# A change to a kernel

A Trainium2 kernel in raw Bass. Each change is traced through the code before it is run; then its result is given, and at the end why.

## The inputs

From the reference program:

~~~python
kernel_name = 'mk_adj_resnorm_d2_adj_64_948a06'
~~~

The reference program's inputs, by name, type and shape:

~~~text
x: float32 [128, 128, 64]
adj: float32 [128, 128, 128]
L0_gnn_W1: float32 [128, 192]
L0_gnn_b1: float32 [192]
L0_gnn_W2: float32 [192, 64]
L0_gnn_b2: float32 [64]
L1_gnn_W1: float32 [64, 64]
L1_gnn_b1: float32 [64]
L1_gnn_W2: float32 [64, 64]
L1_gnn_b2: float32 [64]
L1_gnn_W_ih: float32 [192, 64]
L1_gnn_b_ih: float32 [192]
L1_gnn_W_hh: float32 [192, 64]
L1_gnn_b_hh: float32 [192]
~~~

## The kernel

This version passes the check below. Parts that the changes do not touch are left out, as marked.

~~~python
from contextlib import ExitStack
import numpy as np
import concourse.bass as bass
from concourse import mybir
F32 = mybir.dt.float32
BF16 = mybir.dt.bfloat16
F16 = mybir.dt.float16
I32 = mybir.dt.int32
I16 = mybir.dt.int16
U16 = mybir.dt.uint16
F8 = mybir.dt.float8e5
ALU = mybir.AluOpType
ACT = mybir.ActivationFunctionType
AX = mybir.AxisListType
NB = 128
N = 128
F = 64
H = 192
GB = 8
NG = NB // GB
PG = GB // 2
NQ = NB // 4
# ... lines 23 to 26 left out
EPS = 1e-5
# ... lines 28 to 59 left out
MAIN = (
    "cb mask ct cm nv n12 nvc ss ve od wm vl sx sy xr gt y gxw sxw gyp syp sol s4 fso wv bp gbs flag fsum "
    "rn off rt gov xt vpr vm nn seed gx gy sw sov o0 xg m1 m2 msg gate yt "
    "xh s2 q8 am ao xe vh nnc ini so sqx sqy xgc m1c m2c msc sig tanh cn "
    "ms ml hh hl x1h x1l lnx lny ones hn in xgl bhl ov xl im clr powx powy gd h "
    "br bb da db dc dd dw dg dT0 dT1 dT2 dT3 dN0 dN1 dW0 dW1 dW2 dV0 dV1 dV2 out"
).split()
DENSE = (
    "nd mk sm gx gu gn ua st o0 xg m1 m2 msg gate yt "
    "stc xr sqx sqy xgc m1c m2c msc sig tanh "
    "hn in gt y lnx lny powx powy gd h dA dT0 dX0 out"
# ... lines 71 to 74 left out
    before = i[:, None] <= i[None, :]
# ... lines 76 to 88 left out
def unit(u):
    g = min(u, NG - 1)
    c = slice(0, GB) if u < NG - 1 else slice(PG * (u - g), PG * (u - g) + PG)
    return g, c, slice(c.start * F, c.stop * F), g
def late(u):
    return u >= NG - 1
def gate(u):
    return [4 * u + k for k in ((1, 2, 3, 4) if u < NG else (2, 4, 1, 3))]
# ... lines 97 to 100 left out
    def wait_ge(self, sem, value):
        if value > self.met.get(sem.name, 0):
            self.engine.wait_ge(sem, value)
            self.met[sem.name] = value
class Banks:
# ... lines 106 to 109 left out
    def spare(self, n=1):
        while len(self.held) > 2 - n:
            yield
    def take(self, n=1):
        b = min(x for x in (6, 7) if x not in self.held)
        if n == 1 and self.turn % 2 and not self.held:
            b = 7
        self.turn += 1
        self.held += range(b, b + n)
        return b, [gate for i in range(n) for gate in self.gates[b + i]]
    def give(self, b, name, value, n=1):
        for k in range(b, b + n):
            self.held.remove(k)
            self.gates[k] = [(name, value)]
def follow(order, stages):
    def do(stage, *args):
        if stage in stages:
            stages[stage](*args)
# ... lines 128 to 131 left out
def build(nc, adj, adjt, xt, xn, w1, w1bt, b1, w2, b2, w1g, b1g, w2g, b2g, wih, bih, whh, bhh, cst, out):
    ctx = ExitStack()
    with ctx:
# ... lines 135 to 193 left out
        S2 = sb("S2", [128, NG])
# ... lines 195 to 215 left out
        S4 = sb("S4", [128, NQ])
        XR = [sb(f"XR{i}", [128, GB, F]) for i in range(2)]
        X1 = sb("X1", [128, GB, F])
        st = sb("st", [128, 5, GB])
# ... lines 220 to 225 left out
        S3 = sb("S3", [128, NG])
# ... lines 227 to 252 left out
        def layer1_steps(do, bank, u):
            def step(name, *args):
                do(name, u, *args)
            step("squares1", 0)
            yield
            step("squares1", 1)
            step("power1")
            yield
            step("scale1", 0)
            yield
            step("scale1", 1)
            step("split_x1")
            yield
            for k, (name, sem) in enumerate((("xg", "xgc"), ("m1", "m1c"), ("m2", "m2c"), ("msg", "msc"))):
                yield from bank.spare()
                here = bank.take()
                step(name, *here)
                bank.give(here[0], sem, u + 1)
# ... lines 271 to 274 left out
                if u == NG and k:
                    step(*(("gate_h", 0), ("gate_h", 1), ("gate_hn",))[k - 1], k - 1, [("sy", 9 * NQ)])
                yield
            if u == NG:
                step("gate_i", 0, 0, [])
                step("gt", 2, [])
                step("gate_in", 3, [("sy", 9 * NQ)])
                step("gt_in", 3, [])
                step("gate_i", 1, 1, [])
            for k in range(2 if u < NG else 0):
                yield from bank.spare()
                here = bank.take()
# ... lines 287 to 289 left out
                bank.give(here[0], "sig", 2 * u + k + 1)
                yield
            if u < NG:
                yield from bank.spare()
                here = bank.take()
                step("gate_hn", *here)
                if not late(u):
                    bank.give(here[0], "hn", u + 1)
                yield
                step("gt", *here)
                if late(u):
                    bank.give(here[0], "gt", 2 * u + 1)
                yield
                yield from bank.spare()
                here = bank.take()
                step("gate_in", *here)
                if not late(u):
                    bank.give(here[0], "in", u + 1)
                yield
                step("gt_in", *here)
                if late(u):
                    bank.give(here[0], "gt", 2 * u + 2)
# ... lines 312 to 314 left out
            step("gd")
# ... lines 316 to 318 left out
            if u < NG - 1:
                step("split_h")
                yield
            yield from bank.spare()
            here = bank.take()
# ... lines 324 to 326 left out
            if not late(u):
                step("y", *here)
                bank.give(here[0], "y", u + 1)
                yield
            step("squares2", 0, *here)
            yield
            step("squares2", 1, *here)
            step("power2")
# ... lines 335 to 338 left out
            if late(u):
                bank.give(here[0], "lny", 2 * u + 2)
# ... lines 341 to 345 left out
        def main_order(do):
            bank = Banks()
            def ranks(g):
                do("mask", g)
                yield
                for q in (2 * g, 2 * g + 1):
                    yield from bank.spare()
                    here = bank.take()
                    do("rank_n", q, *here)
                    bank.give(here[0], "q8", q + 1)
# ... lines 356 to 360 left out
                yield from bank.spare()
                here = bank.take()
                do("off", g, *here)
                bank.give(here[0], "ve", g + 1)
            def table(q):
                yield from bank.spare()
                here = bank.take()
                do("rank_t", q, *here)
                bank.give(here[0], "am", q + 1)
                yield
                yield from bank.spare()
                here = bank.take()
                do("rank_ov", q, *here)
                bank.give(here[0], "ao", q + 1)
# ... lines 375 to 377 left out
            def turns(q):
                for k in range(2):
                    yield from bank.spare()
                    here = bank.take()
                    do("x_turn", q, k, *here)
                    bank.give(here[0], "xe", 2 * q + k + 1)
                    yield
            def prep(q):
                yield from bank.spare()
                here = bank.take()
                do("ov", q, *here)
                bank.give(here[0], "ov", q + 1)
                yield
                if q:
                    yield from table(q)
                    yield from turns(q)
                    for k in range(2):
                        yield from bank.spare()
                        here = bank.take()
                        do("v", q, k, *here)
                        yield
                        do("v_low", q, k, *here)
                        bank.give(here[0], "vl", 2 * q + k + 1)
                        yield
                else:
                    yield from turns(q)
                    yield from table(q)
                    yield from bank.spare(2)
                    both = bank.take(), bank.take()
                    for k in range(2):
                        do("v", q, k, *both[k])
                    yield
                    for k in range(2):
                        do("v_low", q, k, *both[k])
                        bank.give(both[k][0], "vl", 2 * q + k + 1)
                    yield
                do("v_out", q)
                yield from bank.spare()
                here = bank.take()
                do("surplus", q, *here)
                bank.give(here[0], "nnc", q + 1)
                yield
            def tail(q):
                yield from bank.spare()
                here = bank.take()
                do("s_ov", q, *here)
                bank.give(here[0], "s4", q + 1)
                yield
                yield from bank.spare()
                here = bank.take()
                do("out0_a", q, *here)
                yield
                do("out0_b", q, *here)
                yield
# ... lines 432 to 437 stand in the diff
            do("load", 1)
            do("consts")
            do("parts")
            finish(ranks(0))
            do("wide_w")
            link = dict.fromkeys("prtnde", iter(()))
            link["p"] = prep(0)
            for _ in range(6):
                next(link["p"])
            do("fold")
            finish(link["p"])
            link["r"] = ranks(1)
            do("dgen", 0, 0)
            do("dgen", 0, 1)
            do("clear", 0)
            for t in range(NQ + 1):
                link["t"] = tail(t - 2) if t > 1 else iter(())
                if t % 2 == 0:
                    link["e"], link["d"] = link["d"], link["n"]
                elif t > 2:
                    link["n"] = layer1_steps(do, bank, t // 2 - 1)
                if t + 1 < NQ:
                    link["p"] = prep(t + 1)
                if t % 2 and t // 2 + 2 < NG:
                    link["r"] = ranks(t // 2 + 2)
                if t == NQ:
                    link["n"] = layer1_steps(do, bank, NG - 1)
                order = FIRST if t == 0 else ORDER[t % 2] if t < NQ - 1 else LAST[t - NQ + 1]
                def between(codes):
                    for c in codes:
                        if c in "01":
                            do("dgen", t + 1, int(c))
                        elif c in "234":
                            do("dgen", t, int(c))
                        elif c == "s":
                            do("seeds", t)
                        elif c == "w":
                            do("switch", t)
                        elif c == "c":
                            do("clear", t + 1)
                        elif c == "l":
                            if t // 2 + 2 < NG:
                                do("load", t // 2 + 2)
                        else:
                            next(link[c], 0)
                between(order[0])
# ... lines 484 to 491 stand in the diff
                    between(order[2 * n])
                if t < 2:
                    do(("weights1", "bias")[t])
# ... lines 495 to 509 stand in the diff
            do("mask", 0)
            for p in range(PG):
                _, gates = bank.take(2)
                do("products", p, gates)
                bank.give(6, "ua", p + 1, 2)
                for m in range(64 * p, 64 * p + 64):
                    do("source", p, m)
                here = bank.take()
                do("stp", p, *here)
                bank.give(here[0], "stc", p + 1)
                here = bank.take()
                do("out0", p, *here)
                bank.give(here[0], "gx", p + 1)
            finish(layer1_steps(do, bank, 0))
        def tensor_layer1(e, pe, s):
            def of_x(o, k, u, w, **flags):
                if s is dense or late(u):
                    return e.matmul(o, BH[:, k - 1, :] if k else BD1[:], XGf[u % 2][:, w], start=True, **flags)
                pe.wait_ge(s["bhl"], 2)
                e.matmul(o, HH[:, k, :], XGh[:, w], start=True, stop=False)
                e.matmul(o, HL[:, k, :], XGh[:, w], start=False, stop=False)
                pe.wait_ge(s["xgl"], u + 1)
                return e.matmul(o, HH[:, k, :], XGl[:, w], start=False, **flags)
            def of_ms(o, k, u, w, **flags):
                if s is dense or late(u):
                    return e.matmul(o, BI[:, k, :], MSf[:, w], stop=True, **flags)
                e.matmul(o, IHL[:, 0, k, :], MSh[:, w], stop=False, **flags)
                e.matmul(o, IHL[:, 1, k, :], MSh[:, w], start=False, stop=False)
                pe.wait_ge(s["ml"], u + 1)
                return e.matmul(o, IHL[:, 0, k, :], MSl[:, w], start=False, stop=True)
            def xg(u, b, gates):
                g, c, w, p = unit(u)
                pe.wait_ge(s["dc"], 16)
                pe.wait_ge(s["lnx"], 2 * u + 2)
                for name, v in gates:
                    pe.wait_ge(s[name], v)
                main_unit = s is main and not late(u)
                if main_unit:
                    pe.wait_ge(s["cb"], 1)
                    pe.wait_ge(s["x1l"], u + 1)
                for k in range(c.start, c.stop, 2):
                    o = PS[:, b, F * k:F * k + 128]
                    if main_unit:
                        e.matmul(o, SQ[:, k:k + 2, :].rearrange("p a n -> p (a n)"), idh[:], start=True, stop=False)
                        last = e.matmul(o, X1l[:, k:k + 2, :].rearrange("p a n -> p (a n)"), idh[:], start=False, stop=True)
                    else:
                        last = e.transpose(o, X1[:, k:k + 2, :].rearrange("p a n -> p (a n)"), ident)
                last.then_inc(s["xg"], 1)
            def m1(u, b, gates):
                g, c, w, p = unit(u)
# ... lines 560 to 564 left out
            def m2(u, b, gates):
                g, c, w, p = unit(u)
# ... lines 567 to 574 left out
            def msg(u, b, gates):
                g, c, w, p = unit(u)
# ... lines 577 to 585 left out
            def gate_h(u, k, b, gates):
                g, c, w, p = unit(u)
# ... lines 588 to 590 left out
            def gate_i(u, k, b, gates):
                g, c, w, p = unit(u)
                pe.wait_ge(s["msc"], u + 1)
                of_ms(PS[:, b, w], k, u, w, start=False).then_inc(s["gate"], 1)
            def gate_hn(u, b, gates):
                g, c, w, p = unit(u)
# ... lines 597 to 599 left out
            def gate_in(u, b, gates):
                g, c, w, p = unit(u)
# ... lines 602 to 604 left out
            def yt(u, h, b, gates):
                g, c, w, p = unit(u)
                main_unit = s is main and not late(u)
# ... lines 608 to 624 left out
        def tensor_main(e):
# ... lines 626 to 766 left out
            def round_b(q, n):
# ... lines 768 to 773 left out
                elif q == NQ - 1:
# ... lines 775 to 778 left out
                if q == NQ - 1:
# ... lines 780 to 822 left out
            def fsum(b, gates):
                pe.wait_ge(s["flag"], 2)
# ... lines 825 to 829 left out
                last.then_inc(s["fsum"], 1)
            follow(main_order, {"rank_n": rank_n, "off": off, "ov": ov, "rank_t": rank_t, "rank_ov": rank_ov, "x_turn": x_turn,
                                "v": v, "v_low": v_low, "surplus": surplus, "seeds": seeds, "round_a": round_a, "round_b": round_b,
                                "s_ov": s_ov, "out0_a": out0_a, "out0_b": out0_b, "out0_c": out0_c, "fsum": fsum,
                                **tensor_layer1(e, pe, s)})
        def tensor_dense(e):
            pe, s = Lane(e), dense
            def products(p, gates):
                pe.wait_ge(s["dX0"], 16)
                for name, v in gates:
                    pe.wait_ge(s[name], v)
                for a in range(2):
                    h = slice(64 * a, 64 * a + 64)
                    e.matmul(PS[:, 6 + a, 0:2 * H], XT[h, p, :], wuv[h, :, :].rearrange("p k n -> p (k n)"),
                             start=True, stop=False)
                    last = e.matmul(PS[:, 6 + a, H:2 * H], on1[:], br[:], start=False, stop=True)
                last.then_inc(s["gu"], 1)
            def source(p, m):
                pe.wait_ge(s["ua"], p + 1)
                pe.wait_ge(s["sm"], 4 * (m - 2) + 1)
                a, r, b = m // 32 % 2, m % 32, 2 * (m % 2)
                for d in range(4):
                    k = 4 * r + d
                    last = e.matmul(PS[:, b + d // 2, 256 * (d % 2):256 * (d % 2) + H],
                                    cs[:, CI + k:CI + k + 1].to_broadcast([128, 128]), AC[0][:, a, H:2 * H],
                                    start=True, stop=True)
                last.then_inc(s["gn"], 1)
            def stp(p, b, gates):
                pe.wait_ge(s["sm"], 256 * p + 256)
                for name, v in gates:
                    pe.wait_ge(s[name], v)
                for a in range(2):
                    e.transpose(PS[:, b, 128 * a:128 * a + 128], AC[2][:, a, 0:128], ident)
                    last = e.transpose(PS[0:64, b, 256 + 128 * a:384 + 128 * a], AC[2][:, a, 128:H], ident)
                last.then_inc(s["st"], 1)
            def out0(p, b, gates):
                pe.wait_ge(s["stc"], p + 1)
                for name, v in gates:
                    pe.wait_ge(s[name], v)
                for a in range(2):
                    o = PS[:, b, 64 * a:64 * a + 64]
                    e.matmul(o, XT[:, p, :], BDC[:, 64 * a:64 * a + 64], start=True, stop=False)
                    e.matmul(o, NNB[0][:, a, :], w2s[:, 0, :], start=False, stop=False)
                    last = e.matmul(o, NNB[0][0:64, 2 + a, :], w2s[0:64, 1, :], start=False, stop=True)
                last.then_inc(s["o0"], 1)
            follow(dense_order, {"products": products, "source": source, "stp": stp, "out0": out0, **tensor_layer1(e, pe, s)})
        def vector_layer1(e, ve, s):
            def squares1(u, h):
                g, c, w, p = unit(u)
                if late(u) and h == 0:
                    ve.wait_ge(s["xr"], 2 * g + c.stop // 4)
                    ve.wait_ge(s["xg"], p)
                    ve.wait_ge(s["powx"], 2 * p)
                    e.tensor_tensor(X1[:, c, :], XR[g % 2][:, c, :], XR[g % 2][:, c, :], ALU.mult).then_inc(s["sqx"], 1)
                    ve.wait_ge(s["sqx"], 2 * u + 1)
                    e.tensor_reduce(st[:, 0, c], X1[:, c, :], AX.X, ALU.add).then_inc(s["sqx"], 1)
            def scale1(u, h):
                g, c, w, p = unit(u)
                if late(u) and h == 0:
                    ve.wait_ge(s["powx"], 2 * u + 2)
                    e.tensor_tensor(X1[:, c, :], XR[g % 2][:, c, :], st[:, 1, c].unsqueeze(2).to_broadcast([128, PG, F]),
                                    ALU.mult).then_inc(s["lnx"], 2)
            def gt(u, b, gates):
                g, c, w, p = unit(u)
                if late(u):
                    ve.wait_ge(s["gate"], gate(u)[2])
                    ve.wait_ge(s["sig"], 2 * u + 1)
                    ve.wait_ge(s["yt"], 2 * p)
                    e.scalar_tensor_tensor(GT[:, w], PS[:, b, w], gbs[:, 2:3], GR[:, w], ALU.add, ALU.mult).then_inc(s["gt"], 1)
            def gt_in(u, b, gates):
                g, c, w, p = unit(u)
                if late(u):
                    ve.wait_ge(s["gate"], gate(u)[3])
                    ve.wait_ge(s["gt"], 2 * u + 1)
                    e.tensor_tensor(GT[:, w], PS[:, b, w], GT[:, w], ALU.add).then_inc(s["gt"], 1)
            def gd(u):
                g, c, w, p = unit(u)
                if late(u):
                    ve.wait_ge(s["tanh"], u + 1)
                    e.tensor_tensor(GT[:, w], XGf[u % 2][:, w], GN[:, w], ALU.subtract).then_inc(s["gd"], 1)
                    ve.wait_ge(s["gd"], 3 * u + 1)
                    ve.wait_ge(s["sig"], 2 * u + 2)
                    e.tensor_tensor(GT[:, w], GT[:, w], GZ[:, w], ALU.mult).then_inc(s["gd"], 1)
            def h(u):
                g, c, w, p = unit(u)
                if late(u):
                    ve.wait_ge(s["gd"], 3 * u + 2)
                    e.tensor_tensor(GT[:, w], GT[:, w], GN[:, w], ALU.add).then_inc(s["gd"], 1)
                    ve.wait_ge(s["gd"], 3 * u + 3)
                    e.tensor_tensor(GT[:, w], GT[:, w], XGf[u % 2][:, w], ALU.add).then_inc(s["h"], 1)
            def squares2(u, h, b, gates):
                g, c, w, p = unit(u)
                if late(u) and h == 0:
                    ve.wait_ge(s["sqy"], 2 * u + 1)
                    ve.wait_ge(s["powy"], 2 * p)
                    e.tensor_reduce(st[:, 2, c], YO[:, c, :], AX.X, ALU.add).then_inc(s["sqy"], 1)
            def scale2(u, h, b, gates):
                g, c, w, p = unit(u)
                if late(u) and h == 0:
                    ve.wait_ge(s["powy"], 2 * u + 2)
                    e.tensor_tensor(YO[:, c, :], PS[:, b, w].rearrange("p (b n) -> p b n", n=F),
                                    st[:, 3, c].unsqueeze(2).to_broadcast([128, PG, F]), ALU.mult).then_inc(s["lny"], 2)
            return {"squares1": squares1, "scale1": scale1, "gt": gt, "gt_in": gt_in, "gd": gd, "h": h, "squares2": squares2,
                    "scale2": scale2}
        def vector_main(e):
            ve, s = Lane(e), main
            def consts():
                ve.wait_ge(s["dc"], 16)
                e.tensor_copy(idb[:], cs[:, CI:CI + 128])
                e.tensor_scalar(nid[:], cs[:, CI:CI + 128], -1.0, None, ALU.mult)
                e.tensor_copy(idh[:], cs[:, CI:CI + 128])
                e.tensor_copy(trt[:], cs[:, CTR:CTR + 128])
                e.tensor_copy(shf[:], cs[:, CTX:CTX + 128])
                e.tensor_copy(tri[:], cs[:, CTI:CTI + 128])
                e.tensor_copy(iot[:], cs[:, CIO:CIO + 64])
                e.tensor_copy(mlr[:], cs[:, CML:CML + 384])
                e.tensor_tensor(CC[:], cs[:, CC0:CC0 + 64], cs[:, CC1:CC1 + 64], ALU.add)
                e.tensor_copy(BDH[:, 0:64], cs[:, CC0:CC0 + 64])
                e.tensor_copy(BDH[:, 64:128], cs[:, CC1:CC1 + 64])
                e.tensor_copy(BDC[:, 0:64], cs[:, CC0:CC0 + 64])
                e.tensor_copy(BDC[:, 64:128], cs[:, CC1:CC1 + 64]).then_inc(s["cb"], 1)
            def mask(g):
                ve.wait_ge(s[f"dT{g % NA}"], 16 * (g // NA + 1))
                ve.wait_ge(s["nn"], 2 * (g - 2))
                ve.wait_ge(s["o0"], 2 * (g - 2))
                e.tensor_scalar(MT[g % 3][:], AT[g % NA][:], 0.0, None, ALU.is_gt).then_inc(s["mask"], 1)
            def count(g):
                if g == 0:
                    counting(e, ve, s)(g)
            def off(g, b, gates):
                io = iot[:].unsqueeze(1).to_broadcast([128, 2 * GB, 64])
                ve.wait_ge(s["ve"], g + 1)
                ve.wait_ge(s["gov"], 2 * (g - 1))
                e.tensor_tensor(SI[g % 2][:].rearrange("p b k n -> p (b k) n"), io,
                                VE[:, g * GB:(g + 1) * GB, :].rearrange("p b k -> p (b k)").unsqueeze(2).to_broadcast([128, 2 * GB, 64]),
                                ALU.is_ge).then_inc(s["ss"], 1)
            def words(q):
                ve.wait_ge(s["am"], q + 1)
                ve.wait_ge(s["ao"], q + 1)
                ve.wait_ge(s["ms"], 1)
                ve.wait_ge(s[f"dW{(q - 2) % 3}"], 64 * ((q - 2) // 3 + 1) if q > 1 else 0)
                e.tensor_tensor(WM[q % 2][:], c7[:], AM[q % 2][:].bitcast(U16), ALU.logical_shift_left).then_inc(s["wm"], 1)
            def dgen(t, m):
                last = m + 5
                ve.wait_ge(s[f"dW{t % 3}"], 64 * (t // 3 + 1) if t < NQ else 0)
                ve.wait_ge(s["gx"], min(9 * (t - 1) + last, 9 * NQ))
                ve.wait_ge(s["gy"], 9 * (t - 2) + last)
                halves = slice(0 if t < NQ else 1, 2 if t else 1)
                d, w = DM[m][:, halves], CW[t % 3]
                if m < 4:
                    e.tensor_scalar(d, w[:, halves, first], 6 - 2 * m, 0xC0C0, ALU.logical_shift_left,
                                    ALU.bitwise_and).then_inc(s["dd"], 1)
                else:
                    e.tensor_scalar(d[:, :, 0:512], w[:, halves, second], 12, 0xC000, ALU.logical_shift_left,
                                    ALU.bitwise_and).then_inc(s["dd"], 1)
            def switch(q):
                ve.wait_ge(s[f"dW{q % 3}"], 64 * (q // 3 + 1))
                ve.wait_ge(s["gy"], 9 * (q - 1) + 1)
                e.tensor_scalar(SW[:].rearrange("p i n -> p (i n)"), CW[q % 3][:, 0, second], 28.0, 2.0, ALU.is_equal,
                                ALU.mult).then_inc(s["sw"], 1)
            def round_a(q, n):
# ... lines 991 to 1000 left out
                if q == 0:
                    ve.wait_ge(s["sxw"], n - 1)
                    ve.wait_ge(s["gxw"], n)
                    e.scalar_tensor_tensor(dst[:, 0:4], tiles(PS[:, b:b + 2, :])[:, :, cols], 0.0, dst[:, 0:4], ALU.max,
                                           ALU.add).then_inc(s["sxw"], 1)
                    ve.wait_ge(s["gx"], n)
                    e.scalar_tensor_tensor(dst[:, 4:6], tiles(PS[:, b + 2:b + 3, :])[:, :, cols], 0.0, dst[:, 4:6], ALU.max,
                                           ALU.add).then_inc(s["sx"], 1)
                    return
                e.scalar_tensor_tensor(dst, tiles(PS[:, b:b + 3, :])[:, :, cols], 0.0, dst, ALU.max, ALU.add).then_inc(s["sx"], 1)
            def round_b(q, n):
                b = 3 * (q % 2)
                ve.wait_ge(s["gyp"] if q == NQ - 1 else s["gy"], n if q == NQ - 1 else 9 * q + n)
# ... lines 1014 to 1019 left out
                if q == NQ - 1:
                    ve.wait_ge(s["syp"], n - 1)
                    e.scalar_tensor_tensor(dst[:, 4:6], tiles(PS[:, b + 2:b + 3, :])[:, :, cols], 0.0, dst[:, 4:6], ALU.max,
                                           ALU.add).then_inc(s["syp"], 1)
                    ve.wait_ge(s["gy"], 9 * q + n)
                    e.scalar_tensor_tensor(dst[:, 0:4], tiles(PS[:, b:b + 2, :])[:, :, cols], 0.0, dst[:, 0:4], ALU.max,
                                           ALU.add).then_inc(s["sy"], 1)
                    return
                e.scalar_tensor_tensor(dst, tiles(PS[:, b:b + 3, :])[:, :, cols], 0.0, dst, ALU.max,
                                       ALU.add).then_inc(s["sy"], 1)
            def wide_w():
                ve.wait_ge(s["da"], 16 * 4)
                e.tensor_scalar(wuv[:, 1, :], wa[:, 1, :], 0.5 * SCALE, None, ALU.mult)
                e.tensor_tensor(wus[:], wa[:, 0, :], wa[:, 1, :], ALU.add).then_inc(s["bp"], 1)
                ve.wait_ge(s["bp"], 1)
                e.tensor_scalar(wuv[:, 0, :], wus[:], SCALE, None, ALU.mult)
                e.tensor_scalar(wus[:], wus[:], SCALE, None, ALU.mult).then_inc(s["bp"], 1)
# ... lines 1037 to 1049 left out
            def fold():
                ve.wait_ge(s["dw"], 16 * DW)
                ve.wait_ge(s["ms"], 1)
                e.tensor_reduce(wst[:, 0:3], w2r[:], AX.X, ALU.add)
                e.tensor_reduce(wst[:, 3:4], b2r[:], AX.X, ALU.add).then_inc(s["bp"], 1)
                ve.wait_ge(s["bp"], 4)
                e.scalar_tensor_tensor(w2c[:], wst[:, 0:3].unsqueeze(2).to_broadcast([128, 3, F]), -1.0 / F, w2r[:],
                                       ALU.mult, ALU.add)
                e.scalar_tensor_tensor(b2c[:], wst[:, 3:4].to_broadcast([128, F]), -1.0 / F, b2r[:], ALU.mult,
                                       ALU.add).then_inc(s["bp"], 1)
                ve.wait_ge(s["bp"], 5)
                e.tensor_scalar(w2s[:], w2c[:], 1.0 / SCALE, None, ALU.mult)
# ... lines 1062 to 1067 left out
            def s_ov(q, b, gates):
                if q == NQ - 1:
# ... lines 1070 to 1074 left out
            def bias():
                ve.wait_ge(s["dg"], 16 * DG)
                e.tensor_tensor(gbs[:, 0:2], gb[:, 0:2], gb[:, 3:5], ALU.add)
                e.tensor_scalar(gbs[:, 2:3], gb[:, 5:6], SCALE, None, ALU.mult)
                for t, by in ((BD1, SCALE), (BI, SCALE * MSCALE), (BH, SCALE)):
                    last = e.tensor_scalar(t[:], t[:], by, None, ALU.mult)
# ... lines 1081 to 1089 left out
            def flag():
                ve.wait_ge(s["s2"], NG)
                ve.wait_ge(s["cn"], 2)
                ve.wait_ge(s["ve"], NG)
                ve.wait_ge(s["msc"], NG - 1)
                e.tensor_reduce(ft[:, 10:11], S3[:, 0:NG - 1], AX.X, ALU.max)
# ... lines 1096 to 1105 left out
                e.tensor_reduce(ft[:, 5:6], bs[:, 0:H], AX.X, ALU.max, apply_absolute_value=True).then_inc(s["flag"], 1)
                ve.wait_ge(s["flag"], 1)
# ... lines 1108 to 1113 left out
                last.then_inc(s["flag"], 1)
            def fsum(b, gates):
                ve.wait_ge(s["fsum"], 1)
                e.tensor_copy(fi[:], PS[0:1, b, 0:1]).then_inc(s["flag"], 1)
            follow(main_order, {"consts": consts, "mask": mask, "count": count, "off": off, "words": words,
                                "dgen": dgen, "switch": switch, "round_a": round_a, "round_b": round_b,
                                "wide_w": wide_w, "fold": fold, "s_ov": s_ov, "bias": bias, "flag": flag, "fsum": fsum,
                                **vector_layer1(e, ve, s)})
        def vector_dense(e):
            ve, s = Lane(e), dense
            def mask(g):
# ... lines 1125 to 1127 left out
                e.tensor_reduce(DEG[:], AT[1][:], AX.X, ALU.add).then_inc(s["nd"], 1)
            def source(p, m):
# ... lines 1130 to 1137 left out
                e.scalar_tensor_tensor(t, src, -2.0, AC[0][:, a:a + 1, 0:H].to_broadcast([128, 4, H]), ALU.mult,
                                       ALU.add).then_inc(s["sm"], 1)
                ve.wait_ge(s["sm"], 4 * m + 1)
                e.scalar_tensor_tensor(t, t, 0.0, AT[1][:, 2 * p + a, 4 * r:4 * r + 4].unsqueeze(2).to_broadcast([128, 4, H]),
                                       ALU.max, ALU.mult).then_inc(s["sm"], 1)
                ve.wait_ge(s["sm"], 4 * m + 2)
                e.tensor_reduce(part, t.rearrange("p d n -> p n d"), AX.X, ALU.add).then_inc(s["sm"], 1)
                ve.wait_ge(s["sm"], 4 * m + 3)
                if r == 0:
                    ve.wait_ge(s["st"], p)
                    e.tensor_copy(total, part).then_inc(s["sm"], 1)
                else:
                    e.tensor_tensor(total, total, part, ALU.add).then_inc(s["sm"], 1)
            def out0(p, b, gates):
                ve.wait_ge(s["o0"], p + 1)
                ve.wait_ge(s["nd"], 1)
                for c in range(2):
                    k = 2 * p + c
                    last = e.scalar_tensor_tensor(XR[0][:, k, :], b2c[:], DEG[:, k:k + 1], PS[:, b, 64 * c:64 * c + 64],
                                                  ALU.mult, ALU.add)
                last.then_inc(s["gx"], 1)
            follow(dense_order, {"mask": mask, "source": source, "out0": out0})
        def scalar_layer1(e, ac, s, parts):
            def squares1(u, h):
                if late(u):
                    return
                ac.wait_ge(s["xr"], parts * (u + 1))
                ac.wait_ge(s["powx"], 2 * u)
                ac.wait_ge(s["xg"], u)
                for k in range(4 * h, 4 * h + 4):
                    last = e.activation(SQ[:, k, :], XR[u % 2][:, k, :], ACT.Square, accum_out=st[:, 0, k:k + 1])
                last.then_inc(s["sqx"], 1)
            def scale1(u, h):
                if late(u):
                    return
                ac.wait_ge(s["powx"], 2 * u + 2)
                ac.wait_ge(s["xg"], u)
                for k in range(4 * h, 4 * h + 4):
                    last = e.activation(X1[:, k, :], XR[u % 2][:, k, :], ACT.Copy, scale=st[:, 1, k:k + 1])
                last.then_inc(s["lnx"], 1)
            def xg(u, b, gates):
                g, c, w, p = unit(u)
                ac.wait_ge(s["xg"], u + 1)
                ac.wait_ge(s["h"], u - 1)
                if s is main and not late(u):
# ... lines 1183 to 1185 left out
            def m1(u, b, gates):
                g, c, w, p = unit(u)
                ac.wait_ge(s["m1"], u + 1)
                ac.wait_ge(s["gt"], 2 * p)
                ac.wait_ge(s["gbs"], 1)
                e.activation(M1f[:, w], PS[:, b, w], ACT.Relu, bias=gb[:, 6:7], scale=1.0 / SCALE).then_inc(s["m1c"], 1)
            def m2(u, b, gates):
                g, c, w, p = unit(u)
                ac.wait_ge(s["m2"], u + 1)
                e.activation(M2[:, c, :].rearrange("p b n -> p (b n)"), PS[:, b, w], ACT.Relu).then_inc(s["m2c"], 1)
            def msg(u, b, gates):
                g, c, w, p = unit(u)
                ac.wait_ge(s["msg"], u + 1)
                if s is main and not late(u):
# ... lines 1200 to 1202 left out
            def gate_i(u, k, b, gates):
                g, c, w, p = unit(u)
# ... lines 1205 to 1208 left out
            def gate_hn(u, b, gates):
                if late(u):
# ... lines 1211 to 1214 left out
            def gate_in(u, b, gates):
                if late(u):
# ... lines 1217 to 1220 left out
            def tanh(u):
                g, c, w, p = unit(u)
                ac.wait_ge(s["gt"], 2 * u + 2)
                e.activation(GN[:, w], GT[:, w], ACT.Tanh, bias=gb[:, 2:3], scale=1.0 / SCALE).then_inc(s["tanh"], 1)
            def y(u, b, gates):
                ac.wait_ge(s["yt"], 2 * u + 2)
                ac.wait_ge(s["lny"], 2 * u)
                e.activation(Y[:].rearrange("p b n -> p (b n)"), PS[:, b, :], ACT.Copy).then_inc(s["y"], 1)
            def squares2(u, h, b, gates):
                if late(u):
                    g, c, w, p = unit(u)
                    if h == 0:
                        ac.wait_ge(s["yt"], 2 * u + 2)
                        ac.wait_ge(s["out"], 16 * p)
                        e.activation(YO[:, c, :].rearrange("p b n -> p (b n)"), PS[:, b, w], ACT.Square).then_inc(s["sqy"], 1)
                    return
                ac.wait_ge(s["y"], u + 1)
                ac.wait_ge(s["powy"], 2 * u)
                for k in range(4 * h, 4 * h + 4):
                    last = e.activation(SY[:, k, :], Y[:, k, :], ACT.Square, accum_out=st[:, 2, k:k + 1])
                last.then_inc(s["sqy"], 1)
            def scale2(u, h, b, gates):
                if late(u):
                    return
                ac.wait_ge(s["powy"], 2 * u + 2)
                ac.wait_ge(s["out"], 16 * u)
                for k in range(4 * h, 4 * h + 4):
                    last = e.activation(YO[:, k, :], Y[:, k, :], ACT.Copy, scale=st[:, 3, k:k + 1])
                last.then_inc(s["lny"], 1)
            return {"squares1": squares1, "scale1": scale1, "xg": xg, "m1": m1, "m2": m2, "msg": msg, "gate_i": gate_i,
                    "gate_hn": gate_hn, "gate_in": gate_in, "tanh": tanh, "y": y,
                    "squares2": squares2, "scale2": scale2}
        def scalar_main(e):
# ... lines 1254 to 1334 left out
            def out0_c(q, b, gates):
                g, c = q // 2, slice(4 * (q % 2), 4 * (q % 2) + 4)
                ac.wait_ge(s["o0"], q + 1)
                ac.wait_ge(s["lnx"], 2 * (g - 1))
                e.activation(XR[g % 2][:, c, :].rearrange("p b n -> p (b n)"), PS[:, b, 0:256], ACT.Copy).then_inc(s["xr"], 1)
            def split_h(u):
                ac.wait_ge(s["h"], u + 1)
                ac.wait_ge(s["yt"], 2 * u)
                ac.wait_ge(s["sqy"], 2 * u)
                e.activation(SYf, GT[:], ACT.Copy).then_inc(s["hh"], 1)
            def split_x1(u):
                if not late(u):
                    ac.wait_ge(s["lnx"], 2 * u + 2)
                    e.activation(SQ[:], X1[:], ACT.Copy).then_inc(s["x1h"], 1)
            def fold():
                ac.wait_ge(s["dw"], 16 * DW)
                ac.wait_ge(s["s2"], 1)
                for k in range(2):
                    ac.wait_ge(s["cn"], k)
                    e.activation(JK[:, 0:F], wbt[:, k, :], ACT.Square, accum_out=wst[:, 4 + k:5 + k]).then_inc(s["cn"], 1)
            follow(main_order, {"rank_n": rank_n, "split_x": split_x, "off": off, "ov": ov, "rank_t": rank_t, "rank_ov": rank_ov,
                                "x_turn": x_turn, "v": v, "v_low": v_low, "surplus": surplus, "seeds": seeds, "s_ov": s_ov, "out0_c": out0_c,
                                "fold": fold, "split_x1": split_x1, "split_h": split_h,
                                **scalar_layer1(e, ac, s, 2)})
        def scalar_dense(e):
            ac, s = Lane(e), {**dense, "xr": dense["gx"]}
            def products(p, gates):
                ac.wait_ge(s["gu"], p + 1)
                ac.wait_ge(s["sm"], 256 * p)
                e.activation(AC[0][:, 0:2, 0:2 * H], PS[:, 6:8, 0:2 * H], ACT.Copy).then_inc(s["ua"], 1)
            def stp(p, b, gates):
                ac.wait_ge(s["st"], p + 1)
                ac.wait_ge(s["o0"], p)
                e.activation(NNB[0][:, 0:2, :].rearrange("p i n -> p (i n)"), PS[:, b, 0:256], ACT.Copy)
                e.activation(NNB[0][0:64, 2:4, :].rearrange("p i n -> p (i n)"), PS[0:64, b, 256:512], ACT.Copy).then_inc(s["stc"], 1)
            follow(dense_order, {"products": products, "stp": stp, **scalar_layer1(e, ac, s, PG)})
        def counting(e, en, s):
            def count(g):
                i = g % 2
                en.wait_ge(s["q8"], 2 * g + 2)
                ends = Q8[i][:].rearrange("p b (k n) -> p b k n", k=2)[:, :, :, 63]
                en.wait_ge(s["cm"], g)
                e.tensor_scalar(CT[:], ends, 127.5, -128.0, ALU.is_gt, ALU.mult).then_inc(s["ct"], 1)
                en.wait_ge(s["ct"], 4 * g + 1)
                e.tensor_tensor(CT[:], CT[:], ends, ALU.add).then_inc(s["ct"], 1)
                en.wait_ge(s["ct"], 4 * g + 2)
                e.tensor_scalar(CT[:], CT[:], 1 / C1, (C1 - C0 - 1) / C1 - (C1 - 1) / (2 * C1), ALU.mult, ALU.add).then_inc(s["ct"], 1)
                en.wait_ge(s["ct"], 4 * g + 3)
                e.tensor_scalar(CT[:], CT[:], WHOLE, None, ALU.add).then_inc(s["ct"], 1)
                en.wait_ge(s["ct"], 4 * g + 4)
                e.tensor_scalar(CM[:], CT[:], -WHOLE, None, ALU.add).then_inc(s["cm"], 1)
                en.wait_ge(s["cm"], g + 1)
                en.wait_ge(s["off"], g)
                e.tensor_scalar(NV[:], CM[:], 0.0, None, ALU.max).then_inc(s["nv"], 1)
                en.wait_ge(s["nv"], g + 1)
                en.wait_ge(s["gov"], 2 * (g - 1))
                en.wait_ge(s["nn"], 2 * (g - 1))
                e.tensor_scalar(N12[i][:], NV[:], float(C1), None, ALU.mult).then_inc(s["n12"], 1)
                e.tensor_tensor(NVC[i][:], NV[:, :, 0], NV[:, :, 1], ALU.add).then_inc(s["nvc"], 1)
                en.wait_ge(s["nvc"], 2 * g + 1)
                e.tensor_scalar(NVC[i][:], NVC[i][:], -float(C1), -2.0 * C0, ALU.mult, ALU.add).then_inc(s["nvc"], 1)
            return count
        def gpsimd_layer1(e, po, s):
            def power1(u):
                g, c, w, p = unit(u)
                po.wait_ge(s["ms"], 1)
                po.wait_ge(s["sqx"], 2 * u + 2)
                po.wait_ge(s["lnx"], 2 * p)
                e.tensor_scalar(st[:, 1, c], st[:, 0, c], F * EPS, 1.0 / F, ALU.add, ALU.mult).then_inc(s["powx"], 1)
                po.wait_ge(s["powx"], 2 * u + 1)
                e.tensor_tensor(st[:, 1, c], st[:, 1, c], st[:, 4, c], ALU.pow).then_inc(s["powx"], 1)
            def power2(u):
                g, c, w, p = unit(u)
                po.wait_ge(s["sqy"], 2 * u + 2)
                po.wait_ge(s["lny"], 2 * p)
                e.tensor_scalar(st[:, 3, c], st[:, 2, c], F * EPS, 1.0 / F, ALU.add, ALU.mult).then_inc(s["powy"], 1)
                po.wait_ge(s["powy"], 2 * u + 1)
                e.tensor_tensor(st[:, 3, c], st[:, 3, c], st[:, 4, c], ALU.pow).then_inc(s["powy"], 1)
            def gt(u, b, gates):
                if late(u):
                    return
                po.wait_ge(s["hn"], u + 1)
                po.wait_ge(s["sig"], 2 * u + 1)
                e.tensor_tensor(GT[:], GT[:], GR[:], ALU.mult).then_inc(s["gt"], 1)
            def gt_in(u, b, gates):
                if late(u):
                    return
                po.wait_ge(s["in"], u + 1)
                po.wait_ge(s["gt"], 2 * u + 1)
                e.tensor_tensor(GT[:], GT[:], M1f, ALU.add).then_inc(s["gt"], 1)
            def gd(u):
                if late(u):
                    return
                po.wait_ge(s["tanh"], u + 1)
                e.tensor_tensor(GT[:], XGf[u % 2], GN[:], ALU.subtract).then_inc(s["gd"], 1)
                po.wait_ge(s["gd"], 3 * u + 1)
                po.wait_ge(s["sig"], 2 * u + 2)
                e.tensor_tensor(GT[:], GT[:], GZ[:], ALU.mult).then_inc(s["gd"], 1)
            def h(u):
                if late(u):
                    return
                po.wait_ge(s["gd"], 3 * u + 2)
                e.tensor_tensor(GT[:], GT[:], GN[:], ALU.add).then_inc(s["gd"], 1)
                po.wait_ge(s["gd"], 3 * u + 3)
                e.tensor_tensor(GT[:], GT[:], XGf[u % 2], ALU.add).then_inc(s["h"], 1)
            return {"power1": power1, "gt": gt, "gt_in": gt_in, "gd": gd, "h": h, "power2": power2}
        def gpsimd_main(e):
            po, s = Lane(e), main
            def setup():
                for t in (BD1[:], BD2[:], BI[:], BH[:], wbt[:], w2r[:], br[:], br2[:]):
                    e.memset(t, 0.0)
                e.memset(c7[:], 7)
                e.memset(st[:, 4, :], -0.5).then_inc(s["ms"], 1)
                e.memset(on1[:], 1.0).then_inc(s["ones"], 1)
            def parts():
                po.wait_ge(s["db"], 32)
                e.tensor_scalar(be[:, 0:H], bs[:, 0:H], -0.5 * SCALE, None, ALU.mult)
                e.tensor_copy(be[:, H:H + F], bs[:, H:H + F]).then_inc(s["bb"], 1)
                for k in range(3):
                    po.wait_ge(s["bb"], 2 * k + 1)
                    e.tensor_copy(bp[:, k, :], be[:]).then_inc(s["bb"], 1)
                    if k < 2:
                        po.wait_ge(s["bb"], 2 * k + 2)
                        e.tensor_tensor(be[:], be[:], bp[:, k, :], ALU.subtract).then_inc(s["bb"], 1)
            def split_xg(u):
                if not late(u):
# ... lines 1461 to 1463 left out
            def split_x1(u):
                if not late(u):
# ... lines 1466 to 1472 left out
            def split_ms(u):
                if not late(u):
# ... lines 1475 to 1483 left out
            def s_ov(q, b, gates):
                if q < NQ - 1:
# ... lines 1486 to 1490 left out
            def seeds(q):
                t = tiles(AC[q % 3][:])
                po.wait_ge(s["nnc"], q + 1)
                for k, h in enumerate((slice(0, 4), slice(4, 6))):
                    po.wait_ge(s["ini"], 2 * q + k + 1)
                    e.tensor_tensor(t[:, h, nat], t[:, h, nat], NNB[q % 2][:, h, :], ALU.mult).then_inc(s["im"], 1)
# ... lines 1497 to 1502 left out
        def sync_main(e):
# ... lines 1504 to 1555 left out
            def store(u):
                g, c, w, p = unit(u)
                sy.wait_ge(s["lny"], 2 * u + 2)
                e.dma_start(out[:, g * GB + c.start:g * GB + c.stop, :], YO[:, c, :]).then_inc(s["out"], 16)
            follow(main_order, {"load": load, "weights": weights, "weights1": weights1, "words": words, "v_out": v_out, "store": store})
            sy.wait_ge(s["out"], 16 * (NG + 1))
            sy.wait_ge(s["flag"], 3)
        def sync_dense(e, gv):
# ... lines 1564 to 1569 left out
            def store(g):
                sy.wait_ge(s["lny"], 2)
# ... lines 1572 to 1581 left out
        with nc.If(over > 0):
            with nc.Fori(0, NG) as gv:
# ... lines 1584 to 1592 left out
def kernel(x, adj, L0_gnn_W1, L0_gnn_b1, L0_gnn_W2, L0_gnn_b2, L1_gnn_W1, L1_gnn_b1, L1_gnn_W2, L1_gnn_b2,
           L1_gnn_W_ih, L1_gnn_b_ih, L1_gnn_W_hh, L1_gnn_b_hh):
    import concourse.bacc as _bacc
    from concourse.bass_utils import run_bass_kernel_spmd as _run
# ... lines 1597 to 1632 left out
~~~

## The check

Each version is built for the chip and then run in the instruction-level simulator with its race detector on. The run must end, and the outputs must be finite and agree with the reference within bounds. A version can fail by a data race, a semaphore race, a deadlock, NaN or inf, wrong values, a read of memory that it has not written, or a refusal by the build. The simulator fills memory that was never written with NaN and refuses most reads of bytes that still belong to an earlier tile.

## Change 1, to the kernel above

~~~diff
--- before.py
+++ after.py
@@ -432,6 +432,11 @@
                 do("out0_c", q, *here)
                 bank.give(here[0], "xr", q + 1)
                 yield
+            def flags():
+                yield from bank.spare()
+                here = bank.take()
+                do("fsum", *here)
+                bank.give(here[0], "flag", 3)
             do("setup")
             do("load", 0)
             do("weights")
@@ -484,8 +489,6 @@
                 for n in range(1, 10):
                     if t:
                         do("round_b", t - 1, n)
-                    if t == NQ and n == 8:
-                        do("flag")
                     between(order[2 * n - 1])
                     if t < NQ:
                         do("round_a", t, n)
@@ -495,15 +498,14 @@
                 finish(link["p"])
                 finish(link["t"])
             link = {"t": tail(NQ - 1), "n": link["n"], "d": link["d"]}
+            next(link["t"])
+            do("flag")
             while link:
                 for c in list(link):
                     if next(link[c], 1):
                         del link[c]
                         if c == "t":
-                            here = bank.take()
-                            do("fsum", *here)
-                            bank.give(here[0], "flag", 3)
-                            link = {"l": layer1_steps(do, bank, NG), **link}
+                            link = {"l": layer1_steps(do, bank, NG), **link, "f": flags()}
         def dense_order(do):
             bank = Banks()
             do("load", 0)
~~~

### Trace

1. The diff, hunk by hunk.
 - Hunk 1 adds the generator `flags()`. It runs `bank.spare()`, `bank.take()` (bank 6 or 7), `do("fsum", *here)` and `bank.give(..., "flag", 3)`.
 - Hunk 2 removes `do("flag")` from `t == NQ, n == 8`.
 - Hunk 3 adds `next(link["t"])` and `do("flag")` before the last loop. It also moves the `fsum` emission from the moment the tail ends into a link entry "f". Semaphores touched are `flag` and `fsum`, and `s4` and the bank gates by order. No buffer is added or resized.

2. Constants: NB=128, GB=8, so NG=16, PG=4, NQ=32. `late(u)` holds for u=15 and u=16. At t=32, "e" is unit 13, "d" is unit 14 and "n" is unit 15. After the rounds, "t" is tail(31).

3. Does the generator protocol hold? `flags()` yields only inside `spare`, then ends, so `next(link[c], 1)` returns 1 and "f" is deleted. When the tail ends, the loop is iterating over the old list t, n, d. The rebuilt dictionary is l, n, d, f, so a later `del link["n"]` still finds its key. "f" is first stepped on the next pass. `next(link["t"])` acts on a fresh generator that has at least one yield, so no StopIteration escapes.

4. Can `take` find no bank? `spare(1)` yields while two banks are held, and `flags()` takes in the same step in which `spare` ends. The removed form took without asking. Holders across a yield are tail(31) between `out0_a` and `out0_c`, and late units in `gate_hn`/`gate_in` and in the `yt` to `scale2` stretch. The printed holders give back after steps that need no second bank. In the worst case "f" runs when all others are done, with `held` empty. The generator cannot spin forever on those lines.

5. Is `flag` still before `fsum` on each engine? Vector emits `flag()` before the last loop, raising `flag` to 1 and then 2. Tensor's `fsum` has `pe.wait_ge(s["flag"], 2)`, then `last.then_inc(s["fsum"], 1)`. Vector's `fsum` waits for `fsum` 1, copies `PS[0:1, b, 0:1]` and raises `flag` to 3. Sync ends with `sy.wait_ge(s["flag"], 3)`. All three increments in the printed stages come from vector, with tensor's wait in between, so no other increment meets these values.

6. Could `flag()` now block forever? Its printed waits are `s2` 16, `cn` 2, `ve` 16, `msc` 15 and, on its own increment, `flag` 1. `msc` 15 is unit 14's `msg`, whose place was already before the old point in the passing order. Moving the consumer later leaves it after its producers. The next taker of fsum's bank waits for `flag` 3. Vector's copy stands at the same point of the common order, ahead of that taker, and depends on earlier entries. No cycle appears. Scalar has no `fsum` stage but tracks the same Banks state, since every engine walks `main_order`.

7. PSUM bank conflict around `fsum`? `take` returns the gates left by the last `give`, for example (`xr`, 32) from tail(31) or `lny` from a late unit. Tensor's stage takes `(b, gates)` as before. The tile is read by vector alone, and the bank's next writer gets (`flag`, 3). The Trainium skill says two engines in one bank and quadrant collide whatever the addresses. Here semaphores guard the whole bank, on both sides of `fsum`. The gate loop of tensor's `fsum` lies in lines left out, which the diff does not alter.

8. `next(link["t"])` emits `s_ov` for q=31 ahead of the last loop, so the tail's later steps come early. All `round_b(31, 1..9)` calls have been issued by then, since the t loop is over. If both banks were held, `spare` would yield and `flag` would come first. Either order keeps producers ahead. Vector's `s_ov` at q=31 now precedes `flag`. Its body and the middle of `flag` are left out. S4 column 31 was not available at the old `flag` point, so an added column can only have become more complete.

9. Did later vector instructions lean on waits made inside the old `flag`? `Lane.wait_ge` drops a wait only if the lane has already met that value. With `flag` moved, `met` is recomputed, and any wait formerly elided is emitted at its own place. Later waits such as `ve.wait_ge(s["yt"], 2 * p)` in `gt` and `ve.wait_ge(s["powy"], 2 * p)` in `squares2` carry their own values.

10. The tail runs ahead, so it ends on pass 4 of the last loop instead of pass 6, and unit 16 ("l") starts one step earlier against unit 15. Does this open a count? Unit 16's `squares1` waits for `xr` 30+2=32, which is `out0_c` of q=31, already issued. `XGf[0]` was unit 14's, and scalar's `xg` waits for `h` 15. Vector's `h(15)` cannot supply it early, because vector's `gt(15)` waits for `yt` 30, which lies behind unit 14's `h`.

11. `sqy` deserves the same test. Unit 15 adds scalar's square (31) and vector's reduce (32), and gpsimd's `power2` waits for 32. Scalar's square of unit 16 could stand in for the reduce if it came first. It waits for `yt` 34, which needs unit 16's `h` on vector. Unit 15 began during t=32, while unit 16 must still do its own scaling, four products and gates. Vector's `squares2(15)` therefore should precede `h(16)` in queue order. The exact lead depends on the LAST strings, which are left out; one step is a small cut.

12. Does `flag` read something now overwritten? The printed operands are `S3[:, 0:NG - 1]`, `bs` and `ft`. The range stops before column 15, and the shown late stages on vector and gpsimd write X1, st, GT and YO, none of these. The hidden middle of `flag` cannot be checked.

13. Weighing: values stay the same, the order stays common to all engines, and the bank ledger is gated. The riskiest new access is `fsum`'s write of bank 6 or 7 while three units share those banks. It closes with `yield from bank.spare()` and the gates from `bank.take()`. The remaining risk is unit 16's shorter lag and the hidden lines. The forecast is a pass.

Verdict before the run: it passes the check (chance of passing: 84 in 100).

### Result

The version passed the check.

## Why change 1 passed

A near version was refused by the build:

~~~text
ValueError: min() iterable argument is empty
  line 831, in tensor_main: follow(main_order, {"rank_n": rank_n, "off": off, "ov": ov, "rank_t": rank_t, "rank_ov": rank_ov, "x_turn": x_turn,
  line 128, in follow: order(do)
  line 503, in main_order: here = bank.take()
  line 114, in take: b = min(x for x in (6, 7) if x not in self.held)
~~~

From that version to this one (the hunks that bear on the fault; 4 others are left out):

~~~diff
--- before.py
+++ after.py
@@ -433,4 +433,9 @@
                 bank.give(here[0], "xr", q + 1)
                 yield
+            def flags():
+                yield from bank.spare()
+                here = bank.take()
+                do("fsum", *here)
+                bank.give(here[0], "flag", 3)
             do("setup")
             do("load", 0)
@@ -501,8 +506,5 @@
                         del link[c]
                         if c == "t":
-                            here = bank.take()
-                            do("fsum", *here)
-                            bank.give(here[0], "flag", 3)
-                            link = {"l": layer1_steps(do, bank, NG), **link}
+                            link = {"l": layer1_steps(do, bank, NG), **link, "f": flags()}
         def dense_order(do):
             bank = Banks()
~~~

The fragile point is the claim of bank 6 or 7 for `fsum`. `take` evaluates `min(x for x in (6, 7) if x not in self.held)` and never waits. The early `next(link["t"])` lets tail(31) end two passes sooner, against a different point of the other units.

The near version has that early step too, but kept a bare `here = bank.take()` under `if c == "t":`. Both banks were in `held` there, and the build stopped with "min() iterable argument is empty". The message does not name the holders; likely they were units 14 and 15, since tail(31) had already given its bank back.

The version that passed defers the claim to `flags()`. Its `yield from bank.spare()` yields while `len(self.held) > 1`, and `take` follows in the same `next`. Each printed holder gives its bank back without asking for another, so the generator ends. In the kernel before the change, the later end of the tail met a free bank.

Order survives as well. Vector emits `flag` first, tensor's `fsum` waits for `flag` 2, vector copies after `fsum` 1, and the bank's next taker is gated on `flag` 3. The deciding rule comes from the code. The four hunks left out of the near diff are not printed; the note above the diff says that they do not bear on the fault.

The trace in hindsight. The forecast was right. Step 4 decided it: it saw that the removed form took a bank without asking and that `flags()` takes only after `spare` ends. The near run confirms that this matters. Steps 3, 5 and 7 close the dictionary, the semaphore chain and the bank gates.

One part of step 4 is false: its list of holders across a yield names only tail(31) and late units. In the near run tail(31) had given its bank back and unit 16 was not yet started, so two held banks mean that unit 14, which is not late, also held one across a yield, in lines left out. The conclusion of step 4 stands, since `flags()` waits for any holder.

Step 6, on the place of unit 14's `msg`, and step 11, on the lead of unit 15 over unit 16, rest on the left-out order strings. Step 8 on column 31 of `S4` and step 12 on the middle of `flag` rest on left-out bodies. The pass settles these doubts for the simulator only; the chip was not run.

To carry over. When a change shifts where one generator ends against others that share two banks, check every unguarded `take` at that end: it needs a `spare` in the same step, and the holders must be able to give back without it.
